# A change to a kernel

A Trainium2 kernel in Tile. Each change is traced through the code before it is run; then its result is given, and at the end why.

## The inputs

The reference program's inputs, by name, type and shape:

~~~text
x: float32 [625, 512]
src: int32 [20625]
dst: int32 [20625]
edge_type_2: int32 [20625]
L0_gnn_basis1: float32 [30, 512, 512]
L0_gnn_att1: float32 [2, 30]
L0_gnn_gate_w1: float32 [2, 512, 1]
L0_gnn_root1: float32 [512, 512]
L0_gnn_bias1: float32 [512]
L0_gnn_basis2: float32 [30, 512, 512]
L0_gnn_att2: float32 [2, 30]
L0_gnn_gate_w2: float32 [2, 512, 1]
L0_gnn_root2: float32 [512, 512]
L0_gnn_bias2: float32 [512]
L0_mix_W_qkv: float32 [512, 1536]
L0_mix_W_out: float32 [512, 512]
L0_mix_b_out: float32 [512]
L0_ffn_Wr: float32 [512, 8]
L0_ffn_br: float32 [8]
L0_ffn_W1: float32 [8, 512, 512]
L0_ffn_b1: float32 [8, 512]
L0_ffn_W2: float32 [8, 512, 512]
L0_ffn_b2: float32 [8, 512]
L1_gnn_W1: float32 [512, 128]
L1_gnn_b1: float32 [128]
L1_gnn_a1s: float32 [128]
L1_gnn_a1d: float32 [128]
L1_gnn_Wsk1: float32 [512, 128]
L1_gnn_bsk1: float32 [128]
L1_gnn_g1: float32 [128]
L1_gnn_be1: float32 [128]
L1_gnn_Wh1: float32 [16, 128, 512]
L1_gnn_bh1: float32 [16, 512]
L1_gnn_Wh2: float32 [16, 512, 128]
L1_gnn_bh2: float32 [16, 128]
L1_gnn_Wsk2: float32 [128, 1024]
L1_gnn_bsk2: float32 [1024]
L1_gnn_W2: float32 [128, 1024]
L1_gnn_b2: float32 [1024]
L1_gnn_a2s: float32 [1024]
L1_gnn_a2d: float32 [1024]
L1_gnn_g2: float32 [1024]
L1_gnn_be2: float32 [1024]
L1_gnn_Wsk3: float32 [1024, 512]
L1_gnn_bsk3: float32 [512]
L1_gnn_W3: float32 [1024, 512]
L1_gnn_b3: float32 [512]
L1_gnn_a3s: float32 [512]
L1_gnn_a3d: float32 [512]
L1_gnn_g3: float32 [512]
L1_gnn_be3: float32 [512]
L1_mix_Wq: float32 [512, 512]
L1_mix_Wkv: float32 [1024, 512]
L1_ffn_Wg: float32 [512, 8]
L1_ffn_W1: float32 [8, 512, 128]
L1_ffn_b1: float32 [8, 128]
L1_ffn_W2: float32 [8, 128, 512]
L1_ffn_b2: float32 [8, 512]
~~~

## The kernel

This version passes the check below. Parts that the changes do not touch are left out, as marked.

~~~python
from contextlib import ExitStack
import concourse.bass as bass
import concourse.tile as tile
from concourse import mybir
from concourse.masks import make_identity, make_upper_triangular
from concourse._compat import with_exitstack
F32 = mybir.dt.float32
F16 = mybir.dt.float16
BF = mybir.dt.bfloat16
I32 = mybir.dt.int32
AF = mybir.ActivationFunctionType
OP = mybir.AluOpType
AX = mybir.AxisListType
PSUM = bass.MemoryType.PSUM
N = 625
P = 125
NT = 5
D = 512
KD = 4
NE = 165
ODG = 11
NW = 626
NB = 30
BGROUPS = (15, 15)
BROWS = 8
EXTRA = 4
NEAR = 2
SURE = 2
BANK = 512
NEG_BIG = -1.0e30
def cols(t):
    return slice(t * P, (t + 1) * P)
def ks(k):
    return slice(k * 128, (k + 1) * 128)
@with_exitstack
def kernel_body(ctx: ExitStack, tc: tile.TileContext, A, out: bass.AP):
    nc = tc.nc
    const = ctx.enter_context(tc.tile_pool(name="const", bufs=1))
    w8 = ctx.enter_context(tc.tile_pool(name="w8", bufs=4, side="right"))
    small = ctx.enter_context(tc.tile_pool(name="small", bufs=3))
    x = const.tile([P, NT, D], F32, name="x")
    xv = const.tile([P, NT, 4 * 129], F32, name="xn")
    xn = xv[:, :, :D]
    xnT = const.tile([128, KD, N], F32, name="xnT")
    cnt0 = const.tile([P, NT, N], F32, name="cnt0")
    cnt1 = const.tile([P, NT, N], F32, name="cnt1")
    ident = const.tile([128, 128], F32, name="ident")
    make_identity(nc, ident)
    eps5 = const.tile([128, 1], F32, name="eps5")
    nc.gpsimd.memset(eps5, 1e-5)
    ones = const.tile([P, 1], F32, name="ones")
# ... lines 52 to 54 left out
    def evac(dst, src):
        turn[0] += 1
        if scalar_only[0] or turn[0] % 2:
            nc.scalar.copy(dst, src)
        else:
            nc.vector.tensor_copy(dst, src)
    def load_w(src, name="w"):
        k = src.shape[0] // 128
        t = w8.tile([128, k, src.shape[1]], F32, tag="w", name=name)
        nc.sync.dma_start(t, src.rearrange("(k p) m -> p k m", p=128))
        return t
    def load_small(pool, src, name):
        t = pool.tile(list(src.shape), F32, name=name)
        nc.sync.dma_start(t, src)
        return t
    def load_row(pool, src, name, p=P):
        t = pool.tile([p, src.shape[0]], F32, name=name)
        nc.sync.dma_start(t, src.partition_broadcast(p))
        return t
    def load_row_sum(pool, a, b, name):
        t = load_row(pool, a, name)
        u = load_row(pool, b, name + "_b")
        nc.gpsimd.tensor_add(t, t, u)
        return t
    def layernorm(src, width, dst, g=None, be=None, leaky=False, tiles=range(NT)):
        for t in tiles:
            n = (width + BANK - 1) // BANK
            w = width // n
            st = small.tile([P, n, 6], F32, name="ln_st")
            for i in range(n):
                nc.vector.bn_stats(st[:, i, :], src(t)[:, i * w:(i + 1) * w])
            mv = small.tile([P, 2], F32, name="ln_mv")
            nc.vector.bn_aggr(mv, st)
            sd = small.tile([P, 1], F32, name="ln_sd")
            nc.scalar.activation(sd, mv[:, 1:2], AF.Sqrt, bias=eps5[:P])
            rs = small.tile([P, 1], F32, name="ln_rs")
# ... lines 91 to 99 left out
    def transpose_rows(psum, src, dst, t, k0=0):
        n = src.shape[1] // 128
        pt = psum.tile([128, n, 128], F32, name="ps1")
        for k in range(n):
            nc.tensor.transpose(pt[:, k, :P], src[:, ks(k)], ident[:P, :P])
        evac(dst[:, k0:k0 + n, cols(t)], pt[:, :, :P])
    def mm_nodes(ps, pairs):
        m = pairs[0][0].shape[1]
        for lo, hi in ((0, BANK), (BANK, N)):
            for i, (l, r) in enumerate(pairs):
                nc.tensor.matmul(ps[:m, lo:hi], l, r[:, lo:hi], start=(i == 0),
                                 stop=(i == len(pairs) - 1))
    def mm(ps, pairs):
        for i, (l, r) in enumerate(pairs):
            nc.tensor.matmul(ps, l, r, start=(i == 0), stop=(i == len(pairs) - 1))
    def feature_map(ps, dst, pool, p, **kw):
        n = dst.shape[-1]
        e = pool.tile([128, N], F32, name="fm", **kw)
        nc.scalar.activation(e[:p, :n], ps, AF.Relu, scale=-1.0)
        nc.scalar.activation(e[:p, :n], e[:p, :n], AF.Exp, scale=-1.0)
        nc.vector.scalar_tensor_tensor(dst, ps, 0.0, e[:p, :n], op0=OP.max, op1=OP.add)
    esrc = ctx.enter_context(ExitStack())
    wpool = esrc.enter_context(tc.tile_pool(name="wmix", bufs=1))
    keep = esrc.enter_context(tc.tile_pool(name="keepA", bufs=2))
    featA = esrc.enter_context(tc.tile_pool(name="featA", bufs=1))
    basis_pool = esrc.enter_context(tc.tile_pool(name="basis", bufs=3))
    stage_pool = esrc.enter_context(tc.tile_pool(name="stage", bufs=2))
    rowsA = esrc.enter_context(tc.tile_pool(name="rowsA", bufs=1))
    adj = ExitStack()
    epool = adj.enter_context(tc.tile_pool(name="edges", bufs=1))
    ohp = adj.enter_context(tc.tile_pool(name="onehot", bufs=9))
    dec = adj.enter_context(tc.tile_pool(name="decode", bufs=1))
    aps = adj.enter_context(tc.tile_pool(name="adj_ps", bufs=1, space=PSUM))
    early2 = adj.enter_context(tc.tile_pool(name="ps2a", bufs=1, space=PSUM))
    early1 = adj.enter_context(tc.tile_pool(name="ps1a", bufs=2, space=PSUM))
    mps = adj.enter_context(tc.tile_pool(name="mix_ps", bufs=2, space=PSUM))
    banks = [early2, early1, lambda: mps.tile([128, D], F32, name="mix")]
    def two_banks():
        return banks[0].tile([128, 2 * BANK], F32, name="ps2")
    def one_bank():
        return banks[1].tile([128, BANK], F32, name="ps1")
    def mix_bank():
        return banks[2]()
    edges_i = epool.tile([P, 3, NE], I32, name="edges_i")
# ... lines 144 to 148 left out
    attT = rowsA.tile([NB, 2], F32, name="attT")
    nc.sync.dma_start(attT, A["L0_gnn_att1"].rearrange("r b -> b r"))
    att2 = rowsA.tile([128, 2 * NB], F32, name="att2")
    nc.sync.dma_start(att2, A["L0_gnn_att2"].rearrange("r b -> (r b)").partition_broadcast(128))
    gw = [load_small(rowsA, A[f"L0_gnn_gate_w{i}"], f"gw{i}") for i in (1, 2)]
    edges = epool.tile([P, 2, NE], F32, name="edges")
    nc.vector.tensor_copy(edges, edges_i[:, 0:2, :])
    iota_i = dec.tile([P, NW], I32, tag="vf", name="iota_i")
    nc.gpsimd.iota(iota_i, pattern=[[1, NW]], base=0, channel_multiplier=0)
    iota = epool.tile([P, NW], F16, name="iota")
    nc.vector.tensor_copy(iota, iota_i)
    def node_field():
        prod = epool.tile([P, NE], I32, name="prod")
        nc.vector.tensor_scalar(prod, edges_i[:, 1, :], 8389.0, None, op0=OP.mult)
        tq = epool.tile([P, NE], I32, name="tq")
        nc.vector.tensor_single_scalar(tq, prod, 20, OP.arith_shift_right)
        d = epool.tile([P, NE], F16, name="dmod")
        nc.vector.scalar_tensor_tensor(d, tq, -float(P), edges[:, 1, :], op0=OP.mult, op1=OP.add)
        r2 = epool.tile([P, NE], F32, tag="prod", name="r2")
        nc.vector.tensor_scalar(r2, edges_i[:, 2, :], 0.0, 2.0, op0=OP.not_equal, op1=OP.mult)
        ex = epool.tile([P, NE], I32, name="ex")
        nc.vector.scalar_tensor_tensor(ex, tq, 4.0, r2, op0=OP.mult, op1=OP.add)
        nc.vector.tensor_scalar(ex, ex, 127.0, None, op0=OP.add)
        w = epool.tile([P, NE], I32, name="wbits")
# ... lines 173 to 175 left out
    main0 = aps.tile([128, BANK], F32, name="main")
    tail0 = aps.tile([128, NW - BANK], F32, name="tail")
    def count_group(g):
        c0 = g * ODG
        od = ohp.tile([P, ODG, 128], BF, name="odg", bufs=2)
        nc.vector.tensor_tensor(od, iota[:, None, :128].to_broadcast([P, ODG, 128]),
                                dmod[:, c0:c0 + ODG, None].to_broadcast([P, ODG, 128]), OP.is_equal)
        for c in range(c0, c0 + ODG):
            os_ = ohp.tile([P, NW], BF, name="os")
            nc.vector.tensor_scalar(os_, iota, edges[:, 0, c:c + 1], wfield[:, c:c + 1],
                                    op0=OP.is_equal, op1=OP.mult)
            nc.tensor.matmul(main0, od[:, c - c0, :], os_[:, :BANK], start=c == 0, stop=c == NE - 1)
            nc.tensor.matmul(tail0, od[:, c - c0, :], os_[:, BANK:], start=c == 0, stop=c == NE - 1)
    def decode_fields(main, tail):
        vf = dec.tile([P, NW], F32, name="vf")
        nc.scalar.copy(vf[:, :BANK], main[:P])
        nc.scalar.copy(vf[:, BANK:], tail[:P])
        mx = dec.tile([P, 2], F32, name="vmax")
        nc.vector.tensor_reduce(mx[:, 0:1], vf, AX.X, OP.max)
        nc.vector.tensor_scalar(mx[:, 1:2], mx[:, 0:1], float(4 ** 10), 1.0e6, op0=OP.is_ge, op1=OP.mult)
        vi = dec.tile([P, NW], I32, name="vi")
        nc.vector.tensor_scalar(vi, vf, float(2 ** 24 - 1), None, op0=OP.min)
        sums = dec.tile([P, 11], F32, name="sums")
        for k in range(10):
            part = dec.tile([P, NW], I32, name="part", bufs=3)
            nc.vector.tensor_scalar(part, vi, 2 * k, 3, op0=OP.arith_shift_right, op1=OP.bitwise_and)
            nc.scalar.activation((cnt1 if k % 2 else cnt0)[:, k // 2, :], part[:, :N], AF.Copy,
                                 accum_out=sums[:, k:k + 1])
        nc.vector.tensor_copy(sums[:, 10:11], mx[:, 1:2])
        tot = dec.tile([P, 1], F32, name="tot")
        nc.vector.tensor_reduce(tot, sums, AX.X, OP.add)
        return tot
    def not_counts(tot):
        ps = one_bank()
        nc.tensor.matmul(ps[:1, :1], ones, tot, start=True, stop=True)
        flag = const.tile([1, 1], I32, name="flag")
        nc.vector.tensor_scalar(flag, ps[:1, :1], float(P * NE), None, op0=OP.not_equal)
        return flag
    def count_any():
        nc.gpsimd.memset(cnt0, 0.0)
        nc.gpsimd.memset(cnt1, 0.0)
        with tc.For_i(0, NE, 1) as c:
            some = dec.tile([P, 3], I32, name="some")
            for i, n in enumerate(("src", "dst", "edge_type_2")):
                nc.sync.dma_start(some[:, i:i + 1], A[n].rearrange("(p c) -> p c", p=P)[:, bass.ds(c, 1)])
            ends = dec.tile([P, 3 + NT], F32, name="some_f")
            nc.vector.tensor_copy(ends[:, 0:1], some[:, 0:1])
# ... lines 223 to 226 left out
            os_ = [ohp.tile([P, NW], BF, name="os") for _ in range(2)]
# ... lines 228 to 230 left out
            for t in range(NT):
                od = ohp.tile([P, 128], BF, name="od", bufs=1)
                nc.vector.tensor_scalar(od, iota[:, :128], ends[:, 3 + t:4 + t], None, op0=OP.is_equal)
                for r, cnt in ((0, cnt0), (1, cnt1)):
                    main = aps.tile([128, BANK], F32, name="main")
                    tail = aps.tile([128, NW - BANK], F32, name="tail")
# ... lines 237 to 240 left out
    def mix_bases_1(wpool):
        w = wpool.tile([128, 2, KD * D], F32, name="wmix")
        src = A["L0_gnn_basis1"].rearrange("b (i c) o -> i b c o", c=BROWS)
        acc = [None]
        def step(q):
# ... lines 246 to 248 left out
            bt = basis_pool.tile([128, KD, D], F32, name="basis")
# ... lines 250 to 256 left out
            if g == 1:
                sg = stage_pool.tile([128, D], F32, name="stage")
                nc.scalar.copy(sg, acc[0])
                for j in range(4):
                    k, p0 = (i0 + j) // 16, 8 * ((i0 + j) % 16)
                    nc.gpsimd.dma_start(w[p0:p0 + 8, :, k * D:(k + 1) * D], sg[32 * j:32 * j + 16, :])
        return w, [lambda q=q: step(q) for q in range(32)]
    def mix_bases_2(wpool):
        w = wpool.tile([128, 2, KD * D], F32, name="wmix")
        for b in range(NB):
            bt = basis_pool.tile([128, KD, D], F32, name="basis")
# ... lines 268 to 276 left out
    def nodes_tile(pool, name):
        return pool.tile([P, NT, D], F32, tag="a", name=name)
    def feats_tile(pool, name):
        return pool.tile([128, KD, N], F32, tag="a", name=name)
    def ones_column(v):
        return v.rearrange("p (a b) -> p a b", b=129)
    def key_value_sums(kvb, kphi, v, p):
        ps = one_bank()
        mm(ps[:, :129], [(kphi[:, t, ks(p)], v[:, t, 129 * p:129 * p + 129]) for t in range(NT)])
        for j in range(2):
            h = slice(64 * j, 64 * j + 64)
            nc.vector.tensor_copy(kvb[h, p, h], ps[h, h])
            nc.vector.tensor_copy(kvb[h, p, 128 + j:129 + j], ps[h, 128:129])
    def mixed_values(r, z, qT, kvb, t, times=None):
        ps = two_banks()
        for p in range(4):
            c = BANK * (p // 2) + 130 * (p % 2)
            mm(ps[:P, c:c + 130], [(qT[:, p, cols(t)], kvb[:, p, :])])
        o = ps[:P].rearrange("p (b c) -> p b c", c=BANK)[:, :, :260].rearrange("p b (i c) -> p b i c", c=130)
        z4 = z.rearrange("p (b i j) -> p b i j", b=2, i=2)
# ... lines 297 to 304 left out
    kphi = keep.tile([P, NT, 516], F32, tag="a", name="kphi")
    v = keep.tile([P, NT, 516], F32, tag="a", name="v")
    qT = featA.tile([128, KD, N], F32, name="qT")
    kvb = const.tile([128, 4, 130], F32, name="kvb")
    nc.gpsimd.memset(kvb, 0.0)
    def key(t):
        ps = one_bank()
        mm(ps[:P], [(xnT[:, k, cols(t)], wk[:, k, :]) for k in range(KD)])
        feature_map(ps[:P], kphi[:, t, :D], dec, P, tag="part", bufs=3)
    def value(t):
        ps = one_bank()
        mm(ps[:P], [(xnT[:, k, cols(t)], wv[:, k, :]) for k in range(KD)])
        d = ones_column(v[:, t, :])
        nc.scalar.copy(d[:, :, :128], ps[:P].rearrange("p (a b) -> p a b", b=128))
        nc.gpsimd.memset(d[:, :, 128:129], 1.0)
    def query(m):
        ps = two_banks()
        mm_nodes(ps, [(wq[:, k, ks(m)], xnT[:, k, :]) for k in range(KD)])
        feature_map(ps[:, :N], qT[:, m, :], dec, 128, tag="part", bufs=3)
    pieces = [lambda f=f, t=t: f(t) for f in (key, value) for t in range(NT)]
    pieces += [lambda m=m: query(m) for m in range(KD)]
# ... lines 326 to 330 left out
    for n in BGROUPS:
        k = BROWS * n
        pick = rowsA.tile([NB, 128], F32, name="att_pick")
# ... lines 334 to 337 left out
        mask = rowsA.tile([128, BROWS], F32, name="att_mask", bufs=2)
        nc.vector.tensor_reduce(mask[:k], ident[:k, :k].rearrange("p (b c) -> p c b", b=n), AX.X, OP.add)
        a = rowsA.tile([128, 32], F32, name=f"att1_{b0}")
# ... lines 341 to 346 left out
    for i in range(2):
        g = rowsA.tile([128, KD, 32], F32, name=f"gwp{i}")
# ... lines 349 to 351 left out
    strips = rowsA.tile([128, 2], F32, name="strips")
    nc.vector.tensor_reduce(strips, ident.rearrange("p (k c) -> p c k", k=4)[:, 0:2, :], AX.X, OP.add)
    row, part = (stage_pool.tile([128, D], F32, name="stage")[:1] for _ in range(2))
    nc.scalar.dma_start(row, A["L0_gnn_bias1"][None, :])
    bias3 = rowsA.tile([65, D], BF, name="bias3")
    nc.gpsimd.memset(bias3, 0.0)
    ones3 = rowsA.tile([65, P], BF, name="ones3")
# ... lines 359 to 365 left out
    def mix(n=1):
        for step in steps[:n]:
            step()
        del steps[:n]
# ... lines 370 to 387 left out
        for _ in range(0 if g == 2 else 2 if g in (5, 8) else 1):
# ... lines 389 to 400 left out
    ps2 = ctx.enter_context(tc.tile_pool(name="ps2", bufs=2, space=PSUM))
    ps1 = ctx.enter_context(tc.tile_pool(name="ps1", bufs=4, space=PSUM))
    banks[:] = [ps2, ps1, one_bank]
    lpool = ctx.enter_context(tc.tile_pool(name="late", bufs=1, side="right"))
    wpool2 = esrc.enter_context(tc.tile_pool(name="wmix2", bufs=1))
    act = esrc.enter_context(tc.tile_pool(name="actR", bufs=2))
    tmpA = esrc.enter_context(tc.tile_pool(name="tmpR", bufs=1))
# ... lines 408 to 411 left out
    def gate_sums(psg, layer, t):
        ps = one_bank()
        for k in range(KD):
            nc.tensor.matmul(ps[32 * k:32 * k + 32, :P], gwp[layer - 1][:, k, :], xnT[:, k, cols(t)],
                             start=True, stop=True)
        g = tmpA.tile([128, P], F32, name="gsum", bufs=2)
        nc.scalar.copy(g, ps[:, :P])
        return lambda: mm(psg[:P, 2 * t:2 * t + 2], [(g, strips)])
    def gates_of(psg):
        gate = tmpA.tile([P, NT, 2], F32, name="gate")
        nc.scalar.activation(gate.rearrange("p t r -> p (t r)"), psg[:P, :2 * NT], AF.Sigmoid)
        return gate
    def aggregated(layer, gate, between=lambda: None):
        yT = []
        for r, cnt in ((0, cnt0), (1, cnt1)):
# ... lines 427 to 429 left out
            y = keep.tile([128, KD, N], F32, tag="a", name=f"yT{layer}_{r}")
# ... lines 431 to 437 left out
    def dense(ps, pairs, first, last):
        for i, (l, r) in enumerate(pairs):
            nc.tensor.matmul(ps[:P], l, r, start=first and i == 0, stop=last and i == len(pairs) - 1)
    def relation_pairs(yT, wm, t):
        return [(yT[r][:, k, cols(t)], wm[:, r, k * D:(k + 1) * D]) for r in range(2) for k in range(KD)]
    psg = one_bank()
    waiting = None
# ... lines 445 to 448 left out
        waiting = late
# ... lines 450 to 453 left out
    waiting = None
    for t in range(NT):
        r = attn[:, t, :]
        z = small.tile([P, 8], F32, name="z")
# ... lines 458 to 460 left out
        waiting = lambda r=r, t=t: transpose_rows(ps1, r, qT, t)
# ... lines 462 to 466 left out
    for n in ("L0_gnn_bias2", "L0_mix_b_out"):
        row = stage_pool.tile([128, D], F32, name="stage")
# ... lines 469 to 481 left out
        with tc.high_priority(offset=400):
# ... lines 483 to 487 left out
    def own_pairs(t):
        return ([(xnT[:, k, cols(t)], root2[:, k, :]) for k in range(KD)]
                + [(attnT[:, k, cols(t)], wout[:, k, :]) for k in range(KD)])
# ... lines 491 to 499 left out
    xd = tc.dram_tile([(8 + EXTRA) * 128, D], F32, name="xd")
    yd = tc.dram_tile([(8 + EXTRA) * 128, D], F32, name="yd")
    zero = stage_pool.tile([128, D], F32, name="stage")
    nc.gpsimd.memset(zero, 0.0)
    for i in range(8 + EXTRA):
        nc.gpsimd.dma_start(xd[128 * i:128 * i + 128, :], zero)
    for i in range(7 + SURE, 8 + EXTRA):
        nc.gpsimd.dma_start(yd[128 * i:128 * i + 128, :], zero)
    def iota_row(width, step, base, name, pool=lpool):
        ti = pool.tile([P, width], I32, name=name + "_i")
        nc.gpsimd.iota(ti, pattern=[[step, width]], base=base, channel_multiplier=0)
        tf = pool.tile([P, width], F32, name=name)
        nc.vector.tensor_copy(tf, ti)
        return tf
# ... lines 514 to 516 left out
    before = lpool.tile([P, P], F32, name="before")
    make_upper_triangular(nc, before, val=1.0, diag=True)
    allp = lpool.tile([P, P], F32, name="allp")
# ... lines 520 to 523 left out
    past = lpool.tile([P, NT + 1, 8], F32, name="past")
    nc.gpsimd.memset(past[:, 0, :], 0.0)
    def expert(w, e, name, pool):
        t = pool.tile([128, KD, D], F32, tag="w", name=name)
        nc.sync.dma_start(t, w[e].rearrange("(k p) m -> p k m", p=128))
        return t
    def load_expert(i, e):
        pool = w8 if i % 6 < 2 else wexp
        return expert(A["L0_ffn_W1"], e, "w1e", pool), expert(A["L0_ffn_W2"], e, "w2e", pool)
    weights = [load_expert(0, 0)]
    logits = [one_bank()]
    lg = lpool.tile([P, NT, 8], F32, name="lg")
    mx = lpool.tile([P, NT], F32, name="mx")
    oh = lpool.tile([P, NT, 8], F32, name="oh")
    pick = lpool.tile([P, NT], F32, name="pick")
    def routed(t):
        if t == NT - 1:
            logits.append(one_bank())
        mm(logits[-1][:P, 8 * t:8 * t + 8], [(xnT[:, k, cols(t)], wr[:, 8 * k:8 * k + 8]) for k in range(KD)])
    def chosen(ps, lo, hi):
        n, ts = hi - lo, slice(lo, hi)
        nc.vector.tensor_add(lg[:, ts, :], ps[:P, 8 * lo:8 * hi].rearrange("p (t e) -> p t e", e=8),
                             br[:, None, :].to_broadcast([P, n, 8]))
        nc.vector.tensor_reduce(mx[:, ts], lg[:, ts, :], AX.X, OP.max)
        nc.vector.tensor_tensor(oh[:, ts, :], lg[:, ts, :], mx[:, ts, None].to_broadcast([P, n, 8]), OP.is_equal)
        nc.vector.tensor_mul(oh[:, ts, :], oh[:, ts, :], down[:, None, :].to_broadcast([P, n, 8]))
        nc.vector.tensor_reduce(pick[:, ts], oh[:, ts, :], AX.X, OP.max)
        nc.vector.tensor_tensor(oh[:, ts, :], oh[:, ts, :], pick[:, ts, None].to_broadcast([P, n, 8]), OP.is_equal)
        for t in range(lo, hi):
            nc.vector.tensor_add(past[:, t + 1, :], past[:, t, :], oh[:, t, :])
# ... lines 554 to 560 left out
        with tc.high_priority(offset=400):
# ... lines 562 to 572 left out
    lpool2 = ctx.enter_context(tc.tile_pool(name="late2", bufs=1, side="right"))
    up = iota_row(128, 1, 1, "up", lpool2)
    row_i = lpool2.tile([128, 1], I32, name="row_i")
    nc.gpsimd.iota(row_i, pattern=[[0, 1]], base=128 * (7 + SURE), channel_multiplier=1)
    last_row = lpool2.tile([128, 1], F32, name="last_row")
# ... lines 578 to 585 left out
    def norm_and_transpose():
        layernorm(lambda t: x[:, t, :], D, lambda t: xn[:, t, :])
        for t in range(NT):
            transpose_rows(ps1, xn[:, t, :], xnT, t)
    def softmax8(pool, ps, bias=None):
        lg = pool.tile([P, NT, 8], F32, name="lg")
# ... lines 592 to 595 left out
        mx = pool.tile([P, NT], F32, name="mx")
# ... lines 597 to 599 left out
        sm = pool.tile([P, NT], F32, name="sm")
# ... lines 601 to 604 left out
    def router(pool, wr, bias=None):
        ps = one_bank()
        for t in range(NT):
            mm(ps[:P, 8 * t:8 * t + 8], [(xnT[:, k, cols(t)], wr[:, 8 * k:8 * k + 8]) for k in range(KD)])
        return softmax8(pool, ps[:P, :8 * NT].rearrange("p (t e) -> p t e", e=8), bias)
    cnt, neg = cnt0, cnt1
    def loops_added(behind):
        far = lpool2.tile([P, 1], F32, name="far")
        nc.vector.tensor_scalar(far, behind[:, 0:1], 0.0, NEG_BIG, op0=OP.mult, op1=OP.add)
        for t in range(NT):
            nc.gpsimd.tensor_add(cnt0[:, t, :], cnt0[:, t, :], cnt1[:, t, :])
            nc.gpsimd.tensor_add(cnt0[:, t, cols(t)], cnt0[:, t, cols(t)], ident[:P, :P])
            nc.vector.tensor_scalar(cnt1[:, t, :], cnt0[:, t, :], 0.0, far, op0=OP.is_equal, op1=OP.mult)
    junk_pool = []
    def weight_dot(dst, w, a):
        junk = junk_pool[-1].tile([128, w.shape[1]], BF, tag="junk", name="junk", bufs=1)
        nc.vector.scalar_tensor_tensor(junk[:w.shape[0]], w, 1.0, a, op0=OP.mult, op1=OP.mult,
                                       accum_out=dst)
    with ExitStack() as st:
        rows = st.enter_context(tc.tile_pool(name="rowsB", bufs=1))
        gather_pool = ExitStack()
        xgp = gather_pool.enter_context(tc.tile_pool(name="xgp", bufs=8 + SURE - NEAR, side="right"))
        wexp = st.enter_context(tc.tile_pool(name="wexp", bufs=8))
        hp = st.enter_context(tc.tile_pool(name="hB", bufs=3))
        weights += [load_expert(i, i) for i in (1, 2)]
        ps = one_bank()
        mm(ps[:P, 0:40], [(before, oh.rearrange("p t e -> p (t e)")),
                          (allp, past[:, :NT, :].rearrange("p t e -> p (t e)"))])
        pse = one_bank()
        mm(pse[:P, :8], [(allp, past[:, NT, :])])
        n_e = pse[:P, :8]
        rk = rows.tile([P, NT, 8], F32, name="rk")
        nc.vector.tensor_mul(rk, oh, ps[:P, 0:40].rearrange("p (t e) -> p t e", e=8))
        near = []
        def one_hot(e):
            sel = hp.tile([128, NT, 128], F32, tag="sel", name="sel", bufs=NEAR)[:P]
            nc.vector.tensor_tensor(sel, up[:, None, :].to_broadcast([P, NT, 128]),
                                    rk[:, :, e:e + 1].to_broadcast([P, NT, 128]), OP.is_equal)
            near.append(sel)
        one_hot(0)
        rank = rows.tile([P, NT], F32, name="rank")
        nc.vector.tensor_reduce(rank, rk, AX.X, OP.add)
        xe = rows.tile([P, 8], F32, name="xe")
# ... lines 648 to 650 left out
        ends = [rows.tile([P, 8], F32, name=f"ends{i}") for i in range(3)]
# ... lines 652 to 656 left out
        start = rows.tile([P, 8], F32, name="start")
# ... lines 658 to 660 left out
        lo = rows.tile([P, NT], F32, name="lo")
        hi = rows.tile([P, NT], F32, name="hi")
        pr = rows.tile([P, NT, 8], F32, name="pr")
        nc.vector.tensor_mul(pr, oh, first[:, None, :].to_broadcast([P, NT, 8]))
        nc.vector.tensor_reduce(lo, pr, AX.X, OP.add)
        pr2 = rows.tile([P, NT, 8], F32, name="pr2")
# ... lines 667 to 670 left out
        slot = rows.tile([P, NT], I32, name="slot")
        nc.vector.tensor_add(slot, lo, hi)
        for e in range(1, NEAR):
            one_hot(e)
        def choices():
            done = rows.tile([1, EXTRA, 8], F32, name="done")
            nc.vector.tensor_tensor(done, cur[:1, None, :].to_broadcast([1, EXTRA, 8]),
                                    blocks[:1, :, None].to_broadcast([1, EXTRA, 8]), OP.is_le)
            eid = rows.tile([1, EXTRA], F32, name="eid")
            nc.vector.tensor_reduce(eid, done, AX.X, OP.add)
            eid_i = rows.tile([1, EXTRA], I32, name="eid_i")
            nc.vector.tensor_scalar(eid_i, eid, 7.0, None, op0=OP.min)
            more = rows.tile([1, 1], I32, name="more")
# ... lines 684 to 686 left out
            top = lpool2.tile([P, NT], F32, name="top")
# ... lines 688 to 691 left out
        for t in range(NT):
            sc = nc.gpsimd.indirect_dma_start(
                out=xd, out_offset=bass.IndirectOffsetOnAxis(ap=slot[:, t:t + 1], axis=0),
                in_=xn[:, t, :], in_offset=None)
            for other in scatters:
                tc.declare_no_dep(sc.ins, other.ins, reason="no slot is used twice")
            scatters.append(sc)
        eid_i, more, top = choices()
        def gathered(i):
            t = xgp.tile([128, D], F32, tag="xg", name="xg")
            nc.sync.dma_start(t, xd[128 * i:128 * i + 128, :])
            return t
        def bias_row(i):
            brow = hp.tile([128, D], F32, name="b2row")
            nc.sync.dma_start(brow, A["L0_ffn_b2"][i].partition_broadcast(128))
            return brow
        brows = {i: bias_row(i) for i in range(3)}
        xg = [None] * NEAR + [gathered(i) for i in range(NEAR, 8 + SURE)]
        weights += [load_expert(i, i) for i in (3, 4, 5)]
        def block(i):
            if i < 8:
                brow = brows[i] if i in brows else bias_row(i)
                w1, w2 = weights[i] if i < 6 else load_expert(i, i)
                bias = b1[:, 4 * i:4 * i + 4]
            else:
                brow = hp.tile([128, D], F32, name="b2row")
                e = nc.values_load(eid_i[:, i - 8:i - 7], engines=(mybir.EngineType.SP,), min_val=0, max_val=7)
                with tc.high_priority(offset=400):
                    w1, w2 = load_expert(i, e)
                bias = hp.tile([128, 4], F32, name="b1x")
                nc.sync.dma_start(bias, A["L0_ffn_b1"].rearrange("p (e m) -> p e m", m=4)[:, e, :])
                nc.sync.dma_start(brow, A["L0_ffn_b2"][e].partition_broadcast(128))
            xgT = hp.tile([128, KD, 128], F32, name="xgT")
            pt = one_bank().rearrange("p (k q) -> p k q", q=128)
            if i < NEAR:
                for k in range(KD):
                    mm(pt[:, k, :], [(xn[:, t, ks(k)], near[i][:, t, :]) for t in range(NT)])
            else:
                src = xg[i] if i < 8 + SURE else gathered(i)
                for k in range(KD):
                    nc.tensor.transpose(pt[:, k, :], src[:, ks(k)], ident)
            nc.scalar.copy(xgT, pt)
            hT = hp.tile([128, KD, 128], F32, name="hTe")
            ps = one_bank().rearrange("p (k q) -> p k q", q=128)
            for m in range(KD):
                mm(ps[:, m, :], [(w1[:, k, ks(m)], xgT[:, k, :]) for k in range(KD)])
            for m in range(KD):
                if m % 2:
                    nc.scalar.activation(hT[:, m, :], ps[:, m, :], AF.Relu, bias=bias[:, m:m + 1])
                else:
                    nc.vector.tensor_scalar(hT[:, m, :], ps[:, m, :], bias[:, m:m + 1], 0.0, op0=OP.add, op1=OP.max)
            def rest():
                ps = two_banks()
                mm(ps[:, :D], [(hT[:, k, :], w2[:, k, :]) for k in range(KD)])
                ye = hp.tile([128, D], F32, name="ye")
                nc.vector.tensor_add(ye, ps[:, :D], brow)
                if i == 7 + SURE:
                    return ye
                (nc.sync if i > 7 + SURE else nc.gpsimd).dma_start(yd[128 * i:128 * i + 128, :], ye)
            return rest
        wl1 = []
        def scores():
            w = w8.tile([128, KD, 258], F32, tag="w", name="wl1")
            junk_pool.append(rows)
            for i, n in ((0, "L1_gnn_W1"), (130, "L1_gnn_Wsk1")):
                nc.sync.dma_start(w[:, :, i:i + 128], A[n].rearrange("(k p) m -> p k m", p=128))
            for k in range(KD):
                for i in range(2):
                    weight_dot(w[:, k, 128 + i:129 + i], w[:, k, :128], a1[i])
            wl1.append(w)
        def last_rows():
            sf = rows.tile([P, NT], F32, name="sf")
            nc.vector.tensor_add(sf, lo, hi)
            ps = two_banks().rearrange("p (t q) -> p t q", q=128)
            for t in range(NT):
                nc.tensor.transpose(ps[:, t, :P], sf[:, t:t + 1].to_broadcast([P, 128]), ident[:P, :P])
            sel = hp.tile([128, NT, 128], F32, tag="sel", name="sel_last", bufs=NEAR)[:, :, :P]
            nc.vector.tensor_scalar(sel, ps[:, :NT, :P], last_row, None, op0=OP.is_equal)
            return sel
        rest = block(0)
        for i in range(1, 8 + SURE):
            if i == 3:
                loops_added(slot)
            if i == 4:
                sel_last = last_rows()
            if i == 7 + SURE:
                scores()
            after = block(i)
            rest()
            rest = after
        ye = rest()
        full = nc.values_load(more, min_val=0, max_val=1)
        with tc.If(full > 0):
            for i in range(8 + SURE, 8 + EXTRA):
                block(i)()
        yg = [xgp.tile([128, D], F32, tag="xg", name="yg")[:P] for _ in range(NT)]
        for t in range(NT):
            nc.gpsimd.indirect_dma_start(out=yg[t], out_offset=None, in_=yd,
                                         in_offset=bass.IndirectOffsetOnAxis(ap=slot[:, t:t + 1], axis=0))
        held = []
        for t in range(NT):
            if t % 2 == 0:
                pair = two_banks() if t < NT - 1 else one_bank()
            held.append(pair[:P, BANK * (t % 2):BANK * (t % 2) + D])
            mm(held[t], [(sel_last[:, t, :], ye)])
        wl1 = wl1[0]
    def leaky(v):
        nc.vector.scalar_tensor_tensor(v, v, 0.2, v, op0=OP.mult, op1=OP.max)
    with ExitStack() as st:
        rows = st.enter_context(tc.tile_pool(name="rowsC", bufs=1))
        gp = st.enter_context(tc.tile_pool(name="gatC", bufs=2))
        junk_pool.append(gp)
        g1p = st.enter_context(tc.tile_pool(name="gat1C", bufs=1))
        mp = st.enter_context(tc.tile_pool(name="mixC", bufs=1))
        mt = st.enter_context(tc.tile_pool(name="mixCt", bufs=2))
        def source_row(s):
            ps = two_banks().rearrange("p (t q) -> p t q", q=128)
            for t in range(NT):
                nc.tensor.transpose(ps[:P, t, :P], s[:, t, 0:1].to_broadcast([P, P]), ident[:P, :P])
            sb = gp.tile([P, NT, P], F32, name="s_src", bufs=1)
            nc.scalar.copy(sb, ps[:P, :NT, :P])
            return sb.rearrange("p t q -> p (t q)")
        class Attention:
            def __init__(self, s):
                self.s, self.sb = s, source_row(s)
                self.den = small.tile([P, NT], F32, name="den")
                self.cT = g1p.tile([P, NT, N], F32, name="cT")
                self.w = []
                for t in range(NT):
                    self.tile(t)
                self.rd = small.tile([P, NT], F32, name="rd")
                nc.vector.reciprocal(self.rd, self.den)
            def tile(self, t):
                sd = self.s[:, t, 1:2]
                w = gp.tile([P, N], F32, name="gat_w")
                m = small.tile([P, 3], F32, name="gat_m")
                nc.vector.tensor_tensor_reduce(out=w, in0=neg[:, t, :], in1=self.sb, op0=OP.add, op1=OP.max,
                                               scale=1.0, scalar=-3.0e38, accum_out=m[:, 0:1])
                e = gp.tile([P, N], F32, name="gat_e")
                nc.scalar.activation(e, w, AF.Identity, bias=sd, scale=1.0)
                leaky(e)
                nc.vector.tensor_scalar(m[:, 1:2], m[:, 0:1], sd, -1.0, op0=OP.add, op1=OP.mult)
                nc.vector.scalar_tensor_tensor(m[:, 2:3], m[:, 1:2], 0.2, m[:, 1:2], op0=OP.mult, op1=OP.min)
                nc.scalar.activation(e, e, AF.Exp, bias=m[:, 2:3])
                nc.vector.tensor_tensor_reduce(out=w, in0=e, in1=cnt[:, t, :], op0=OP.mult, op1=OP.add,
                                               scale=1.0, scalar=0.0, accum_out=self.den[:, t:t + 1])
                pt = two_banks().rearrange("p (t q) -> p t q", q=128)
                fill()
                for j in range(NT):
                    nc.tensor.transpose(pt[:P, j, :P], w[:, cols(j)], ident[:P, :P])
                evac(self.cT[:, :, cols(t)], pt[:P, :NT, :P])
        fillers = []
        def fill(n=1):
            for f in fillers[:n]:
                f()
            del fillers[:n]
        kphi = nodes_tile(mp, "kphi1")
        qT = mp.tile([128, KD, N], F32, name="qT1")
        w_ = {}
        def key(t):
            ps = one_bank()
            mm(ps[:P], [(xnT[:, k, cols(t)], w_["k"][:, k, :]) for k in range(KD)])
            feature_map(ps[:P], kphi[:, t, :], mt, P)
        def value(t):
            ps = one_bank()
            mm(ps[:P], [(xnT[:, k, cols(t)], w_["v"][:, k, :]) for k in range(KD)])
            v = xv[:, t, :].rearrange("p (a b) -> p a b", b=129)
            nc.scalar.mul(v[:, :, :128], ps[:P].rearrange("p (a b) -> p a b", b=128), 1.0 / N)
            nc.gpsimd.memset(v[:, :, 128:129], 1.0)
        def query(m):
            ps = two_banks()
            mm_nodes(ps, [(w_["q"][:, k, ks(m)], xnT[:, k, :]) for k in range(KD)])
            feature_map(ps[:, :N], qT[:, m, :], mt, 128)
        def kv(p):
            key_value_sums(kvb, kphi, xv, p)
        def mixed(t):
            z = mt.tile([P, 8], F32, name="z")
            r = mt.tile([128, N], F32, name="fm")[:P, :D]
            mixed_values(r, z, qT, kvb, t, float(N))
            nc.vector.tensor_add(x[:, t, :], x[:, t, :], r)
        w_["k"] = load_w(A["L1_mix_WkvT"][:, 0:512], "wk1")
        w_["v"] = load_w(A["L1_mix_WkvT"][:, 512:1024], "wv1")
        y1 = g1p.tile([P, NT, 128], F32, name="y1")
        y1T = g1p.tile([128, N], F32, name="y1T")
        in_order = tc.manual_schedule(engines={mybir.EngineType.PE})
        in_order.__enter__()
        with ExitStack() as s1:
            lp = s1.enter_context(tc.tile_pool(name="gat1", bufs=1))
            h1 = lp.tile([P, NT, 130], F32, name="h1")
            sk1 = lp.tile([P, NT, 128], F32, name="sk1")
            sc1 = h1[:, :, 128:130]
            def scaled(t, m):
                nc.vector.scalar_tensor_tensor(x[:, t, :], m, top[:, t:t + 1], x[:, t, :], op0=OP.mult, op1=OP.add)
            def arrived(t):
                scaled(t, yg[t])
                st6 = small.tile([P, 6], F32, name="ln_st")
                nc.vector.bn_stats(st6, x[:, t, :])
                mv = small.tile([P, 2], F32, name="ln_mv")
                nc.vector.bn_aggr(mv, st6)
                sd = small.tile([P, 1], F32, name="ln_sd")
                nc.scalar.activation(sd, mv[:, 1:2], AF.Sqrt, bias=eps5[:P])
                return mv, sd
            def normal(t, mv, sd):
                rs = small.tile([P, 2], F32, name="ln_rs2")
                nc.vector.reciprocal(rs[:, 0:1], sd)
                nc.vector.tensor_scalar(rs[:, 1:2], mv[:, 0:1], rs[:, 0:1], -1.0, op0=OP.mult, op1=OP.mult)
                nc.scalar.activation(xn[:, t, :], x[:, t, :], AF.Identity, scale=rs[:, 0:1], bias=rs[:, 1:2])
            def turned(t):
                pt = one_bank().rearrange("p (k q) -> p k q", q=128)
                for k in range(KD):
                    nc.tensor.transpose(pt[:, k, :P], xn[:, t, ks(k)], ident[:P, :P])
                return pt
            def projected(t, pt):
                nc.scalar.copy(xnT[:, :, cols(t)], pt[:, :, :P])
                ps = one_bank()
                mm(ps[:P, :258], [(xnT[:, k, cols(t)], wl1[:, k, :]) for k in range(KD)])
                return ps
            def placed(t, ps):
                nc.scalar.copy(h1[:, t, :], ps[:P, :130])
                nc.vector.tensor_add(sk1[:, t, :], ps[:P, 130:258], bb1)
            with tc.manual_schedule(engines={mybir.EngineType.DVE, mybir.EngineType.Activation}):
                for t in range(NT):
                    scaled(t, held[t])
                stats, pts, sums = {0: arrived(0)}, {}, {}
                for t in range(NT + 2):
# ... lines 917 to 926 left out
            hp = s1.enter_context(tc.tile_pool(name="heads", bufs=2))
# ... lines 928 to 931 left out
            for t in range(NT):
                ps = one_bank()
                mm(ps[:P, :128], [(att.cT[:, j, cols(t)], h1[:, j, :128]) for j in range(NT)])
                nc.vector.scalar_tensor_tensor(y1[:, t, :], ps[:P, :128], att.rd[:, t:t + 1], sk1[:, t, :],
                                               op0=OP.mult, op1=OP.add)
# ... lines 937 to 943 left out
            acc = lp.tile([128, N], F32, name="acc")
            def first_half(h):
                hm = feats_tile(hp, "hm")
                for m in range(KD):
                    ps = two_banks()
                    mm_nodes(ps, [(wh[h // 4][0][:, h % 4, ks(m)], y1T)])
                    b = bh1[:, 4 * h + m:4 * h + m + 1]
                    if m % 2:
                        nc.scalar.activation(hm[:, m, :], ps[:, :N], AF.Relu, bias=b)
                    else:
                        nc.vector.tensor_scalar(hm[:, m, :], ps[:, :N], b, 0.0, op0=OP.add, op1=OP.max)
                return hm
            def second_half(h, hm):
                sg = acc if h == 0 else hp.tile([128, N], F32, name="sg")
                for lo, hi in ((0, BANK), (BANK, N)):
                    ps = one_bank()[:, :hi - lo]
                    mm(ps, [(wh[h // 4][1][:, 4 * (h % 4) + m, :], hm[:, m, lo:hi]) for m in range(KD)])
                    nc.scalar.activation(sg[:, lo:hi], ps, AF.Sigmoid, bias=bh2[:, h:h + 1])
                if h:
                    nc.vector.tensor_add(acc, acc, sg)
            wh = []
            behind = None
            for h in range(16):
                if h % 4 == 0:
                    wh1 = w8.tile([128, 4, 512], F32, tag="w", name="wh1")
                    nc.sync.dma_start(wh1, A["L1_gnn_Wh1"][h:h + 4].rearrange("h p k -> p h k"))
                    wh2 = w8.tile([128, 16, 128], F32, tag="w", name="wh2")
# ... lines 971 to 980 left out
        with ExitStack() as s2:
            lp = s2.enter_context(tc.tile_pool(name="gat2", bufs=1))
            wl2 = w8.tile([128, 2, 1024], F32, tag="w", name="wl2")
            for i, n in enumerate(("L1_gnn_W2", "L1_gnn_Wsk2")):
                nc.sync.dma_start(wl2[:, i, :], A[n])
            wa2 = rows.tile([128, 2], F32, name="wa2")
            for i, n in enumerate(("L1_gnn_a2s", "L1_gnn_a2d")):
                a2 = gp.tile([128, 1024], F32, name="a_row", bufs=1)
                nc.sync.dma_start(a2, A[n].partition_broadcast(128))
                weight_dot(wa2[:, i:i + 1], wl2[:, 0, :], a2)
            gb = rows.tile([16, 128], F32, name="gb")
            nc.sync.dma_start(gb[0:8, :], A["L1_gnn_g2"].rearrange("(k p) -> k p", p=128))
            nc.sync.dma_start(gb[8:16, :], A["L1_gnn_be2"].rearrange("(k p) -> k p", p=128))
            y2T = lp.tile([128, 8, N], F32, name="y2T")
            with tc.tile_pool(name="rows2", bufs=1) as rp:
                y2 = rp.tile([P, NT, 1024], F32, name="y2")
                bb2 = load_row(rp, A["L1_gnn_b2"], "bb2")
                bsk2 = gp.tile([128, 1024], F32, name="a_row", bufs=1)
# ... lines 999 to 1002 left out
                gbT = rows.tile([128, 16], F32, name="gbT")
                nc.vector.tensor_copy(gbT, ps[:, :16])
                query(0)
                sc2 = rp.tile([P, NT, 2], F32, name="sc2")
                ps = one_bank()
                for t in range(NT):
                    mm(ps[:P, 2 * t:2 * t + 2], [(y1T[:, cols(t)], wa2)])
                nc.vector.tensor_copy(sc2.rearrange("p t i -> p (t i)"), ps[:P, :2 * NT])
                def skip(t):
                    for c in range(2):
                        ps = one_bank()
                        mm(ps[:P], [(y1T[:, cols(t)], wl2[:, 1, c * BANK:(c + 1) * BANK])])
                        o = y2[:, t, c * BANK:(c + 1) * BANK]
                        nc.vector.tensor_add(o, ps[:P], bb2[:, c * BANK:(c + 1) * BANK])
                def nodes_again():
                    for lo, hi in ((0, 3), (3, NT)):
                        ps = one_bank().rearrange("p (t q) -> p t q", q=128)
                        for t in range(lo, hi):
                            nc.tensor.transpose(ps[:P, t - lo, :], y1T[:, cols(t)], ident)
                        evac(y1[:, lo:hi, :], ps[:P, :hi - lo, :])
# ... lines 1023 to 1026 left out
                aT = rp.tile([128, N], F32, name="aT")
                ps = two_banks()
                mm_nodes(ps, [(y1[:, j, :], att.cT[:, j, :]) for j in range(NT)])
                nc.scalar.copy(aT, ps[:, :N])
                kv(0)
                kv(1)
                def second(t):
                    ps = two_banks()
                    for c in range(2):
                        mm(ps[:P, c * BANK:(c + 1) * BANK],
                           [(aT[:, cols(t)], wl2[:, 0, c * BANK:(c + 1) * BANK])])
                    nc.vector.scalar_tensor_tensor(y2[:, t, :], ps[:P], att.rd[:, t:t + 1], y2[:, t, :],
                                                   op0=OP.mult, op1=OP.add)
                    st6 = small.tile([P, 2, 6], F32, name="ln_st2")
                    for i in range(2):
                        nc.vector.bn_stats(st6[:, i, :], y2[:, t, i * BANK:(i + 1) * BANK])
                    mv = small.tile([P, 2], F32, name="ln_mv")
                    nc.vector.bn_aggr(mv, st6)
                    sd = small.tile([P, 1], F32, name="ln_sd")
                    nc.scalar.activation(sd, mv[:, 1:2], AF.Sqrt, bias=eps5[:P])
                    rs = small.tile([P, 2], F32, name="ln_rs2")
# ... lines 1048 to 1050 left out
                def columns(t):
                    for c in range(2):
                        pt = one_bank().rearrange("p (k q) -> p k q", q=128)
                        for k in range(4):
                            nc.tensor.transpose(pt[:, k, :P], y2[:, t, ks(4 * c + k)], ident[:P, :P])
                        for k in range(4 * c, 4 * c + 4):
                            nc.scalar.activation(y2T[:, k, cols(t)], pt[:, k % 4, :P], AF.Identity,
                                                 scale=gbT[:, k:k + 1], bias=gbT[:, 8 + k:9 + k])
                        leaky(y2T[:, 4 * c:4 * c + 4, cols(t)])
# ... lines 1060 to 1062 left out
                sc3 = rows.tile([P, NT, 2], F32, name="sc3")
                def third(t):
                    ps = one_bank()
                    mm(ps[:P], [(y2T[:, k, cols(t)], w3[k // 4][:, k % 4, :]) for k in range(8)])
                    nc.scalar.copy(h3[:, t, :], ps[:P])
                    for i in range(2):
                        weight_dot(sc3[:, t, i:i + 1], h3[:, t, :], a3[i])
# ... lines 1070 to 1078 left out
            lp = s2.enter_context(tc.tile_pool(name="gat3", bufs=1))
# ... lines 1080 to 1083 left out
            sk3 = lp.tile([P, NT, D], F32, name="sk3")
            def skip3(t):
                ps = one_bank()
                mm(ps[:P], [(y2T[:, k, cols(t)], ws3[k // 4][:, k % 4, :]) for k in range(8)])
                nc.vector.tensor_add(sk3[:, t, :], ps[:P], bb3)
            third(NT - 1)
# ... lines 1090 to 1092 left out
            rowsD = ctx.enter_context(tc.tile_pool(name="rowsD", bufs=1, side="right"))
            wg = load_small(rowsD, A["L1_ffn_Wg"], "wg")
            logits = one_bank()
            def routed(t):
                transpose_rows(ps1, xn[:, t, :], xnT, t)
                mm(logits[:P, 8 * t:8 * t + 8], [(xnT[:, k, cols(t)], wg[:, 8 * k:8 * k + 8]) for k in range(KD)])
            for t in range(NT):
                ps = one_bank()
                mm(ps[:P], [(att.cT[:, j, cols(t)], h3[:, j, :]) for j in range(NT)])
                nc.vector.scalar_tensor_tensor(sk3[:, t, :], ps[:P], att.rd[:, t:t + 1], sk3[:, t, :],
                                               op0=OP.mult, op1=OP.add)
# ... lines 1104 to 1111 left out
    with ExitStack() as st:
        rows = st.enter_context(tc.tile_pool(name="rowsE", bufs=1))
        hp = st.enter_context(tc.tile_pool(name="hD", bufs=2))
        b1 = load_small(rows, A["L1_ffn_b1"], "fb1")
        b2 = load_small(rows, A["L1_ffn_b2"], "fb2")
        twos = rows.tile([8, P], F32, name="twos")
# ... lines 1118 to 1120 left out
        for c in range(2):
            t_ = w8.tile([128, 16, 128], F32, tag="w", name="fw1")
# ... lines 1123 to 1125 left out
        for c in range(2):
            t_ = w8.tile([128, 4, 512], F32, tag="w", name="fw2")
# ... lines 1128 to 1130 left out
        m8 = rows.tile([P, NT, 8], F32, name="m8")
        for t in range(NT):
            nc.vector.max(m8[:, t, :], probs[:, t, :])
        tot = rows.tile([P, NT], F32, name="s2")
        nc.vector.tensor_add(tot, m8[:, :, 0], m8[:, :, 1])
        nc.vector.reciprocal(tot, tot)
        tp = rows.tile([P, NT, 2], F32, name="tp")
        nc.vector.tensor_mul(tp, m8[:, :, 0:2], tot[:, :, None].to_broadcast([P, NT, 2]))
        pb = [rows.tile([128, NT, P], F32, name=f"pb{i}") for i in range(2)]
        hs = rows.tile([128, 8, N], F32, name="hs")
        def hidden(e):
            ps = two_banks()
            mm_nodes(ps, [(w1[e // 4][:, 4 * (e % 4) + k, :], xnT[:, k, :]) for k in range(KD)])
            return ps
        def gated(e, ps):
            gs = []
            for i in range(2):
                gt = hp.tile([128, N], F32, name=f"gelu{i}")
                nc.vector.tensor_mul(gt, ps[:, :N], pb[i].rearrange("p t q -> p (t q)"))
                nc.scalar.activation(gt, gt, AF.Gelu, bias=b1[:, e:e + 1])
                gs.append(gt)
            (nc.vector if e == 7 else nc.gpsimd).tensor_add(hs[:, e, :], gs[0], gs[1])
        ps = one_bank()
        mm(ps[:P], [(twos, b2)])
        brow = rows.tile([P, D], F32, name="brow")
# ... lines 1156 to 1168 left out
        def summed(ps, t, es):
            for e in es:
                nc.tensor.matmul(ps[:P], hs[:, e, cols(t)], w2[e // 4][:, e % 4, :], start=e == 0, stop=e == 7)
# ... lines 1172 to 1174 left out
        for t in range(NT):
# ... lines 1176 to 1181 left out
            ot = hp.tile([P, D], F32, name="ot")
# ... lines 1183 to 1185 left out
def _slices(a, m):
    return a.reshape(-1, 128, m).transpose(1, 0, 2).reshape(128, -1)
_LAYOUT = {
# ... lines 1189 to 1199 left out
_RENAME = {"L1_mix_Wq": "L1_mix_WqT", "L1_mix_Wkv": "L1_mix_WkvT"}
def kernel(**inputs):
# ... lines 1202 to 1208 left out
    for name, a in inputs.items():
# ... lines 1210 to 1212 left out
        aps[_RENAME.get(name, name)] = nc.dram_tensor(
            f"in_{name}_dram", a.shape, _mybir.dt.from_np(a.dtype), kind="ExternalInput").ap()
    out = nc.dram_tensor("out_0_dram", (N, D), F32, kind="ExternalOutput").ap()
# ... lines 1216 to 1220 left out
~~~

## The check

Each version is built for the chip and then run in the instruction-level simulator with its race detector on. The run must end, and the outputs must be finite and agree with the reference within bounds. A version can fail by a data race, a semaphore race, a deadlock, NaN or inf, wrong values, a read of memory that it has not written, or a refusal by the build. The simulator fills memory that was never written with NaN and refuses most reads of bytes that still belong to an earlier tile. Tile gives a tile its slot at its first write; tiles of one tag take their slots in the order in which the code first writes them, while other ready work may be reordered; a deadlock over slots is found when the kernel is built.

## Change 1, to the kernel above

~~~diff
--- before.py
+++ after.py
@@ -8,6 +8,7 @@
 F16 = mybir.dt.float16
 BF = mybir.dt.bfloat16
 I32 = mybir.dt.int32
+F32R = mybir.dt.float32r
 AF = mybir.ActivationFunctionType
 OP = mybir.AluOpType
 AX = mybir.AxisListType
@@ -746,7 +747,10 @@
                 ye = hp.tile([128, D], F32, name="ye")
                 nc.vector.tensor_add(ye, ps[:, :D], brow)
                 if i == 7 + SURE:
-                    return ye
+                    parts = [hp.tile([128, D], F32R, tag="xgT", name=f"ye_part{j}") for j in range(2)]
+                    nc.scalar.copy(parts[0], ye)
+                    nc.vector.tensor_sub(parts[1], ye, parts[0].bitcast(F32))
+                    return parts
                 (nc.sync if i > 7 + SURE else nc.gpsimd).dma_start(yd[128 * i:128 * i + 128, :], ye)
             return rest
         wl1 = []
@@ -765,7 +769,7 @@
             ps = two_banks().rearrange("p (t q) -> p t q", q=128)
             for t in range(NT):
                 nc.tensor.transpose(ps[:, t, :P], sf[:, t:t + 1].to_broadcast([P, 128]), ident[:P, :P])
-            sel = hp.tile([128, NT, 128], F32, tag="sel", name="sel_last", bufs=NEAR)[:, :, :P]
+            sel = hp.tile([128, NT, 128], F32R, tag="sel", name="sel_last", bufs=NEAR)[:, :, :P]
             nc.vector.tensor_scalar(sel, ps[:, :NT, :P], last_row, None, op0=OP.is_equal)
             return sel
         rest = block(0)
@@ -793,7 +797,7 @@
             if t % 2 == 0:
                 pair = two_banks() if t < NT - 1 else one_bank()
             held.append(pair[:P, BANK * (t % 2):BANK * (t % 2) + D])
-            mm(held[t], [(sel_last[:, t, :], ye)])
+            mm(held[t], [(sel_last[:, t, :], part) for part in ye])
         wl1 = wl1[0]
     def leaky(v):
         nc.vector.scalar_tensor_tensor(v, v, 0.2, v, op0=OP.mult, op1=OP.max)
~~~

### Trace

1. The hunks, in order.
   - Hunk 1 adds the name `F32R` (float32r).
   - Hunk 2: for block 9, `rest()` makes two [128, 512] F32R tiles with `tag="xgT"` in `hp`, written by ScalarE and VectorE, and returns the list.
   - Hunk 3: `sel_last` becomes F32R under tag "sel".
   - Hunk 4: each `held[t]` is summed from two matmuls instead of one.

2. Who receives the list? The condition is `if i == 7 + SURE`, so i = 9. In `for i in range(1, 8 + SURE)` the trips i = 1 to 9 call the previous `rest()`. At i = 1 that is block 0's and at i = 5 block 4's. At i = 9 it is block 8's, which sends its result to yd. Block 9's `rest` runs in `ye = rest()`, so `ye` is the list of two. Its only printed later use is `for part in ye`. No printed line still treats it as a tile.

3. Slots of "xgT". `xgT = hp.tile([128, KD, 128], F32, name="xgT")` has no tag, so the name serves; `tag="prod", name="r2"` shares a slot with `name="prod"` in the same style. `hp` has bufs=3. The old tile is 4·128·4 = 2048 bytes and each part is 512·4 = 2048 bytes, so the tag does not grow. Blocks 0 to 9 write ten tiles. Blocks 7, 8 and 9 hold the three slots last. Part 0 takes block 7's and part 1 block 8's, both read only by first-layer matmuls issued earlier. Neither wait depends on the parts.

4. Does holding two slots across the `If` deadlock? Both parts live until the `held` matmuls after `tc.If(full > 0)`. Inside, `block(i)()` runs for i = 10 and 11. Block 10's `xgT` takes the slot of block 9, whose readers precede block 9's `rest`. Block 11's `xgT` needs block 10's slot, released by the sixteen matmuls `(w1[:, k, ks(m)], xgT[:, k, :])` of block 10. Those read only block 10's weights and `xgT`; none waits on block 11 or on anything after the `If`. One remaining slot suffices, with less overlap.

5. Slots of "sel". bufs=NEAR=2. `one_hot(0)` and `one_hot(1)` are first, and `sel_last` is third, at i == 4. It takes the slot of `near[0]`, last read by block 0's matmuls. Five by 128 elements of 4 bytes is 2560 bytes, as before. The order is unchanged by the dtype.

6. Are all bytes written before they are read? `ye` is written on 128 partitions by `nc.vector.tensor_add(ye, ps[:, :D], brow)`. `nc.scalar.copy(parts[0], ye)` covers all of part 0, and `tensor_sub` covers all of part 1. `tensor_sub` reads part 0 through `bitcast(F32)`, the same tile, so Tile orders VectorE behind ScalarE. `sel` is written over [:, :, :P] on 128 partitions, and the matmul reads `sel_last[:, t, :]`, 128 by 125, inside that.

7. Are the operands legal? `tensor_sub` has both inputs in SBUF from partition 0. `tensor_scalar` has one PSUM tensor input and an SBUF output. The F32R outputs are 4-byte and in SBUF. The two matmul operands are both F32R, and each was written as F32R by its producer, so no plain float32 data is relabelled on the way to TensorE. The moving width is 512, one bank; the stationary has 125 columns. The Trainium skill's PSUM page says a float32r matmul forces col_grp but clears only the written quadrants. The skill states no rule on an odd stationary count, so that stays a residual risk. None of the changed lines reduces or accumulates into F32R.

8. Are the sums right? `mm` gives part 0 start=True, stop=False and part 1 start=False, stop=True. For t = 0, 2 and 4 the output is columns 0 to 511 of the pair; for t = 1 and 3, columns 512 to 1023, a separate bank. A `start` clears only its own bank, and each group is closed before the next. `pair` for t = 4 is `one_bank()`, 512 columns, which fits.

9. Precision. The one-hot entries are 0 and 1, exact in any rounding. Part 0 is `ye` rounded to float32r, and part 1 is the remainder rounded likewise. If the copy does not round in the simulator, part 0 is the whole value and part 1 zero, so the error is one float32r rounding at most. Should the first part lose low bits, the second carries them. The consumer `scaled(t, held[t])` reads PSUM F32 as before. The values of `ye` stay finite.

10. Weighing. Slots close by step 4, written bytes by step 6, accumulation by step 8. The riskiest new access is the F32R matmul in `mm(held[t], ...)`, closed by both operands being written as F32R; what remains is an unstated builder rule on its shape. The forecast is that the version passes.

Verdict before the run: it passes the check (chance of passing: 77 in 100).

### Result

The version deadlocked.

~~~text
DeadlockException: Deadlock detected!
Tile wh2_3911 (needed by I-3912, InstDMACopy from kernel.py::975) is waiting for a slot of tag 'w' of pool 'w8' (bufs=4); all of that tag's slots are held by wh1_3909, wk1_3481, wl1_3214, wv1_3483.
Tile xgT_3332 (needed by I-3313, BassTileConditionalBlock from kernel.py::788) is waiting for a slot of tag 'xgT' (without tag= or offset=, a tile's tag is its name) of pool 'hB' (bufs=3); only 2 of that tag's slots are held (by ye_part0_3295, ye_part1_3296), but this control-flow block can't start until as many are free as its body uses.
If the tiles on a line above must be live at the same time, raise bufs= for their tag or give some of them another tag.
  line 1220, in kernel: with _tile.TileContext(nc) as tc:
~~~

## Trying a fix

The second line of the message is the root. Both parts take `tag="xgT"` in `hB`, whose bufs=3, and live until the `held` matmuls, which follow `tc.If(full > 0)`. The `If` body calls `block(i)()` for i = 10 and 11, so it writes two `xgT` tiles, and the block cannot start until two slots are free. Three less the two held by `ye_part0_3295` and `ye_part1_3296` leaves one. The `wh2_3911` line follows: `wl1_3214`, `wk1_3481` and `wv1_3483` serve work behind the `If`. The line `parts = [hp.tile(...)]` set this off. A repair must leave two `xgT` slots free. Tag "xg" of `xgp` has eight slots of the same 2048 bytes, and its `If` body also needs two; a new tag would take more space.

~~~diff
--- before.py
+++ after.py
@@ -748,5 +748,5 @@
                 nc.vector.tensor_add(ye, ps[:, :D], brow)
                 if i == 7 + SURE:
-                    parts = [hp.tile([128, D], F32R, tag="xgT", name=f"ye_part{j}") for j in range(2)]
+                    parts = [xgp.tile([128, D], F32R, tag="xg", name=f"ye_part{j}") for j in range(2)]
                     nc.scalar.copy(parts[0], ye)
                     nc.vector.tensor_sub(parts[1], ye, parts[0].bitcast(F32))
~~~

The parts reuse slots of early gathered rows, already read by their blocks. Six of the eight remain, enough for the two of the `If` body; afterwards the five `yg` tiles beside two parts make seven. Tag "xgT" is as in the kernel that passed, and no space is added. The left-out closing of `gather_pool` likely follows the `yg` readers, hence likely the parts' readers too. What remains is the float32r matmul with 125 stationary columns, which the deadlock may have hidden. Chance of passing: 84 in 100.

The patched version passed the check.

The run confirms that moving both parts to tag "xg" of `xgp` ends the deadlock over slots and that the float32r matmuls pass the simulator's check; the patched version was not run on a chip. The patch cures the fault and gives up no part of the change, only two slots of `xgp`. Leaving one part under "xgT" and giving the other tag "ye" of `hp` would, by the same count, also leave two slots of each; that form was not run.

## Why change 1 failed

The deciding rule comes from the message: a control-flow block "can't start until as many are free as its body uses". What is held from before a Tile `If` by readers that must come behind it cannot be released to let it start.

In the passing kernel block 9 returned `ye`, one slot of its own tag in `hp`. The `If` body's two `ye` tiles fitted in the other two, and no `xgT` tile had a reader behind the `If`.

On a chip. The build stops while the instructions are being ordered, so no program exists and nothing reaches a chip.

The trace in hindsight. Step 4 asked the right question and closed it wrongly. It said "One remaining slot suffices, with less overlap", having let block 11's `xgT` reuse block 10's slot inside the `If`. That treats the body as instructions whose slots are claimed one by one. Tile schedules an `If` as a discrete unit. Counting `xgT` over the two trips of `range(8 + SURE, 8 + EXTRA)`, adding the two parts and comparing with `bufs=3` gives 4 against 3.

Step 3 counted the slots only up to block 9 and never set them against the body's demand; its finding that the parts' own slots come free is right. Step 10 then rested on "Slots close by step 4" and named the F32R matmul as the riskiest access. The patched version keeps those F32R operands and passes.

To carry over. When a tile is written before a Tile `If` and still used after it, add its slots to the number of tiles of that tag that the `If` body makes over all its trips, and compare the sum with `bufs`; reuse between trips inside the body does not count.
